# A change to a kernel

A Trainium2 kernel in raw Bass. Each change is traced through the code before it is run; then its result is given, and at the end why.

## The inputs

From the reference program:

~~~python
kernel_name = 'mk_audio_tower_d1_tok_audfeat256_r4_bad35e'
~~~

The reference program's inputs, by name, type and shape:

~~~text
x: float32 [64, 4, 256]
L0_tok_W1: float32 [64, 4]
L0_tok_b1: float32 [64]
L0_tok_W2: float32 [64, 64]
L0_tok_b2: float32 [64]
L0_tok_W3: float32 [64, 4]
L0_tok_b3: float32 [64]
L0_tok_W4: float32 [64, 64]
L0_tok_b4: float32 [64]
L0_attn_Wq: float32 [64, 64]
L0_attn_bq: float32 [64]
L0_attn_Wk: float32 [64, 64]
L0_attn_bk: float32 [64]
L0_attn_Wv: float32 [64, 64]
L0_attn_bv: float32 [64]
L0_attn_Wg: float32 [64, 192]
L0_attn_bg: float32 [192]
L0_attn_input_bias: float32 [64]
L0_attn_norm_scale: float32 [64]
L0_ffn_Wr: float32 [64, 8]
L0_ffn_br: float32 [8]
L0_ffn_W1: float32 [8, 64, 64]
L0_ffn_b1: float32 [8, 64]
L0_ffn_g1: float32 [8, 64]
L0_ffn_be1: float32 [8, 64]
L0_ffn_m1: float32 [8, 64]
L0_ffn_v1: float32 [8, 64]
L0_ffn_W2: float32 [8, 64, 64]
L0_ffn_b2: float32 [8, 64]
L0_ffn_g2: float32 [8, 64]
L0_ffn_be2: float32 [8, 64]
L0_ffn_m2: float32 [8, 64]
L0_ffn_v2: float32 [8, 64]
L0_ffn_Wo: float32 [8, 64, 64]
L0_ffn_bo: float32 [8, 64]
~~~

## The kernel

This version passes the check below. Parts that the changes do not touch are left out, as marked.

~~~python
from contextlib import ExitStack
import concourse.bass as bass
from concourse import mybir
F32 = mybir.dt.float32
ALU = mybir.AluOpType
ACT = mybir.ActivationFunctionType
AX_X = mybir.AxisListType.X
P = 128
D = 64
T = 256
NB = 64
GB = 8
SB = GB // 2
G = NB // GB
PC = SB * T
HC = PC // 2
C = 128
CENTER = 56.0
E = 8
LN_EXP, LN, SIGMOID = "natural_log_exp_and_others", "natural_log", "sigmoid_and_others"
EP = E // 2
UW = T + 1
# ... lines 23 to 25 left out
ROWS = ["bq", "bk", "bv", "bgi", "bgf", "bgo", "input_bias", "norm_scale"]
# ... lines 27 to 34 stand in the diff
N_WARM = 14
RMS_SCALE = 2.0 ** 40
def build(nc, x, tok_W1, tok_b1, tok_W2, tok_b2, tok_W3, tok_b3, tok_W4, tok_b4, Wq, bq, Wk, bk, Wv, bv,
          Wg, bg, input_bias, norm_scale, Wr, br, W1, b1, g1, be1, m1, v1, W2, b2, g2, be2, m2, v2, Wo, bo, out):
    with ExitStack() as ctx:
        def sb(name, shape):
            return ctx.enter_context(nc.sbuf_tensor(name, shape, F32))
# ... lines 42 to 49 left out
        w_x = sb("w_x", [P, 2, D])
        w2T = sb("w2T", [P, D])
        w4T = sb("w4T", [P, D])
# ... lines 53 to 70 left out
        decay_ends = sb("decay_ends", [P, G * GB])
# ... lines 72 to 78 stand in the diff
        LF = sb("LF", [P, PC])
        LI = sb("LI", [P, PC])
        EU = sb("EU", [P, PC])
        W = sb("W", [P, PC])
        K = sb("K", [P, PC])
        Q = sb("Q", [P, PC])
        V = sb("V", [P, PC])
        EO = sb("EO", [P, PC])
# ... lines 87 to 92 left out
        HR = sb("HR", [P, PC])
        AT = sb("AT", [P, GB, 3 * C])
        SQL = sb("SQL", [P, PC])
        RSL = sb("RSL", [P, PC])
        wide_f = sb("wide_f", [P, 2])
        wide_i = ctx.enter_context(nc.sbuf_tensor("wide_i", [1, 1], mybir.dt.int32))
        sel = RSL[:, HC:HC + P]
        vk, m_row, mq = SQL[:, 0:HC], SQL[:, HC:PC], RSL[:, 0:HC]
        att_rows = SQL[0:NV, 2 * P:3 * P]
        bn_rows = SQL[0:NBN, P:2 * P]
        w2_raw = RSL[0:D, 0:P]
# ... lines 104 to 110 stand in the diff
        BOW = LF[:, 0:T]
        wb = NN[:, 0:PC].rearrange("p (t c) -> p t c", t=2)
# ... lines 113 to 119 left out
        TBALL = ctx.enter_context(nc.psum_tensor("TB", [P, 2048], F32))
# ... lines 121 to 127 stand in the diff
        def hs(h):
            return slice(HC * h, HC * h + HC)
        def tc(j):
            return slice(512 * j, 512 * j + 512)
        def rowsof(ap, c=T):
            return ap.rearrange("p (n c) -> p n c", c=c)
        def hh(a, h):
            return HH[:, bass.ds(a * PC + HC * h, HC)]
# ... lines 136 to 151 left out
        cleared = sem("cleared")
# ... lines 153 to 164 left out
        rows_out = sem("rows_out")
# ... lines 166 to 172 stand in the diff
            "qe_out", "nn_out", "nq_out", "den_mm", "den_sq", "den_out",
            "at_mm", "at_out", "ut_mm", "ut_out", "av_mm", "tmp_out", "hr_a", "hr_out", "o_h",
            "sqo_out", "rms_mm", "rms_add", "rr_ln", "rr_out", "y_out", "h2_out",
            "l2c_mm", "sq2_out", "var2_mm", "rs2_ln", "rs2_out", "xn2_out", "feat_out",
            "li_out", "m_out", "t1_out", "lf2_out", "fs_out", "cr_out", "one_out")}
        b = {n: sem("b_" + n) for n in (
# ... lines 179 to 190 left out
        def settle(engine, it, mix, att, late):
            if mix:
                engine.wait_ge(s["feat_out"], SB * it)
            if att:
                engine.wait_ge(s["h1_out"], 2 * it)
            if late:
                engine.wait_ge(s["o_h"], 2 * it - 2)
        def plain_pass(engine, turn, prepare=None, again=None):
            engine.wait_ge(wide_ready, 1)
            wide = engine.value_load(wide_i[:, :], min_val=0, max_val=1)
            with engine.If(wide != 0):
# ... lines 202 to 207 left out
                engine.wait_ge(s["feat_out"], 2 * SB * G)
# ... lines 209 to 220 left out
        def _(sp):
# ... lines 222 to 226 left out
            with nc.allow_non_contiguous_dma(reason="weights of 64 x 4"):
                for j in range(4):
                    for i, w in enumerate((tok_W1, tok_W3)):
                        sp.dma_start(w_x[32 * j:32 * j + 4, i, :], w.rearrange("o d -> d o")).then_inc(mix_loaded, 16)
# ... lines 231 to 234 left out
            for i, w in enumerate((Wg[:, D:2 * D], Wg[:, 0:D], Wk, Wq, Wg[:, 2 * D:3 * D], Wv)):
                for h in range(2):
                    sp.dma_start(wproj[half[h], i, :], w).then_inc(att_loaded, 16)
# ... lines 238 to 245 left out
            for g in range(2, G):
                sp.wait_ge(s["fin_mm"], 2 * (g - 1))
# ... lines 248 to 250 left out
            with sp.If(wide != 0):
                for g in range(G, 2 * G):
                    sp.wait_ge(s["fin_mm"], 2 * (g - 1))
# ... lines 254 to 264 left out
        def _(pool):
            nc.gpsimd.memset(ident[:, :], 0.0).then_inc(id_ready, 1)
            pool.wait_ge(id_ready, 1)
            nc.gpsimd.affine_select(out=ident[:, :], in_=ident[:, :], compare_op=ALU.not_equal, fill=1.0, base=0,
# ... lines 269 to 275 stand in the diff
            nc.gpsimd.memset(RESTART[:, :], 1.0).then_inc(cleared, 1)
            nc.gpsimd.memset(feat[:, :], 0.0).then_inc(cleared, 1)
            nc.gpsimd.memset(ones_row[:, :], 1.0).then_inc(cleared, 1)
# ... lines 279 to 290 left out
            for h in range(2):
                pool.dma_start(fw1[half[h], :, :].rearrange("d p (e h) -> d (p e) h", e=2),
                               W1.rearrange("e d h -> d e h")).then_inc(ffn_loaded, 16)
                pool.dma_start(fw2[half[h], :, D * h:D * h + D], w2v[h]).then_inc(ffn_loaded, 16)
                pool.dma_start(fwo[half[h], :, :], wov[h]).then_inc(ffn_loaded, 16)
                pool.dma_start(fwo_sw[half[1 - h], :, :], wov[h]).then_inc(ffn_loaded, 16)
# ... lines 297 to 303 stand in the diff
                a, l = it - 1, it - 2
# ... lines 305 to 315 stand in the diff
                        pool.wait_ge(s["k_out"], 2 * a + h + 1)
                        after(pool, s["nn_out"], 2 * a)
                        for c in range(2):
                            r = slice(2 * h, 2 * h + 2)
                            mm = nc.gpsimd.tensor_tensor(KU3[:, r, (C + 1) * c:(C + 1) * c + C],
                                                         rowsof(K[:, :])[:, r, C * c:C * c + C],
                                                         rowsof(EU[:, :])[:, r, C * c:C * c + C], ALU.mult)
                        mm.then_inc(s["ku_out"], 1)
# ... lines 324 to 332 left out
                    for h in range(2):
                        pool.wait_ge(s["qe_out"], 2 * a + h + 1)
                        pool.wait_ge(s["nn_out"], 2 * a + h + 1)
                        for c in range(2):
                            r = slice(2 * h, 2 * h + 2)
                            v = rowsof(LI[:, :])[:, r, C * c:C * c + C]
                            mm = nc.gpsimd.tensor_tensor(v, NN3[:, r, (C + 1) * c:(C + 1) * c + C], v, ALU.mult)
                        mm.then_inc(s["nq_out"], 1)
                if late:
                    for n in range(SB):
                        pool.wait_ge(s["xn2_out"], 2 * l + n // 2 + 1)
                        pool.wait_ge(s["feat_out"], SB * l + n)
# ... lines 345 to 354 left out
            def clear_feat():
                pool.wait_ge(s["feat_out"], SB * G)
                pool.wait_ge(ahead["h2"], 2 * N_AHEAD)
                nc.gpsimd.memset(feat[:, :], 0.0).then_inc(feat_cleared, 1)
                nc.gpsimd.memset(U3[:, :, 0:1], 0.0).then_inc(feat_cleared, 1)
# ... lines 360 to 367 left out
        def _(act):
# ... lines 369 to 371 left out
            for r, i, v in ((4, 0, tok_b1), (5, 0, tok_b2), (4, 1, tok_b3), (5, 1, tok_b4), (6, 1, tok_b4)):
                for j in range(4):
# ... lines 374 to 393 stand in the diff
                        act.wait_ge(ahead["l1_mm"], 2 * (done + i) + k + 1)
                        nc.scalar.activation(H1[i % 2][:, k, :], TB[k][:, :], ACT.Relu,
                                             bias=bn_t[:, 0, i % EP:i % EP + 1]).then_inc(ahead["h1"], 1)
                if i > 0:
                    j = i - 1
                    for k in range(2):
                        act.wait_ge(ahead["l2_mm"], 2 * (done + j) + k + 1)
                        nc.scalar.activation(H2_AHEAD[j][:, k, :], TB[2 + k][:, :], ACT.Relu,
                                             bias=t2_pos[:, k, j % EP:j % EP + 1]).then_inc(ahead["h2"], 1)
            def turn(it, mix, att, late, plain=False):
                a, l = it - 1, it - 2
                gm, ga, gl = (it - G, a - G, l - G) if plain else (it, a, l)
                last = not plain and it == G
# ... lines 407 to 409 left out
                if att:
# ... lines 411 to 413 left out
                    for h in range(2):
                        act.wait_ge(s["lnc_mm"], 2 * a + h + 1)
                        nc.scalar.activation(SQ[:, hs(h)], QB[h][:, :], ACT.Square).then_inc(s["sq_out"], 1)
                if last:
                    ahead_step(0)
                if late:
                    after(act, s["rms_add"], 2 * l)
                    for h in range(2):
# ... lines 422 to 428 stand in the diff
                        nc.scalar.activation(SQL[:, hs(h)], HR[:, hs(h)], ACT.Square).then_inc(s["sqo_out"], 1)
                if last_late:
                    ahead_step(5)
# ... lines 432 to 441 left out
                    nc.scalar.preload_act_table_set(SIGMOID)
# ... lines 443 to 449 stand in the diff
                        nc.scalar.activation(SQ[:, hs(h)], QB[h][:, :], ACT.Sigmoid, bias=neg_bf)\
                            .then_inc(s["f_sig"], 1)
                    for h in range(2):
                        act.wait_ge(s["proj_mm"], 12 * a + 2 + h + 1)
# ... lines 454 to 460 stand in the diff
                        act.wait_ge(s["proj_mm"], 12 * a + 6 + h + 1)
                        nc.scalar.activation(Q[:, hs(h)], QB[2 + h][:, :], ACT.Identity, bias=col("bq"))\
                            .then_inc(s["q_out"], 1)
# ... lines 464 to 470 stand in the diff
                        nc.scalar.activation(EO[:, hs(h)], QB[h][:, :], ACT.Sigmoid, bias=col("bgo"))\
# ... lines 472 to 476 left out
                if late and not att:
# ... lines 478 to 483 left out
                if att or late:
                    nc.scalar.preload_act_table_set(LN_EXP)
                if late:
                    for h in range(2):
                        act.wait_ge(s["rr_ln"], 2 * l + h + 1)
                        nc.scalar.activation(RSL[:, hs(h)], RSL[:, hs(h)], ACT.Exp, scale=-0.5)\
                            .then_inc(s["rr_out"], 1)
# ... lines 491 to 497 stand in the diff
                    after(act, s["ku_out"], 2 * a)
# ... lines 499 to 503 left out
                    nc.scalar.activation(CARRY3[:, :, C:C + 2], rowsof(RS[:, :])[:, :, C - 1:C].to_broadcast([P, SB, 2]),
                                         ACT.Exp, scale=0.5).then_inc(s["lam_out"], 1)
                if att and plain:
                    act.wait_ge(s["lf2_out"], a - G + 1)
                    nc.scalar.activation(RS[:, :], LF[:, :], ACT.Exp).then_inc(s["fs_out"], 1)
                    for h in range(2):
# ... lines 510 to 520 stand in the diff
                        nc.scalar.activation(W[:, hs(h)], W[:, hs(h)], ACT.Exp, scale=-1.0, bias=CENTER)\
                            .then_inc(s["et_out"], 1)
# ... lines 523 to 529 stand in the diff
                        nc.scalar.activation(LF[:, hs(h)], QB[h][:, :], ACT.Identity).then_inc(s["ut_out"], 1)
                if late:
                    for h in range(2):
                        act.wait_ge(s["var2_mm"], 2 * l + h + 1)
                        nc.scalar.activation(RSL[:, hs(h)], QB[h][:, :], ACT.Ln, bias=TOK_EPS).then_inc(s["rs2_ln"], 1)
                    for h in range(2):
                        act.wait_ge(s["rs2_ln"], 2 * l + h + 1)
# ... lines 537 to 543 stand in the diff
                        act.wait_ge(s["av_mm"], SB * a + n + 1)
                        nc.scalar.activation(SQ[:, C * n:C * n + C], QB[n][:, C:2 * C], ACT.Identity,
                                             scale=CARRY3[:, n, C:C + 1]).then_inc(s["tmp_out"], 1)
                if mix:
                    for h in range(2):
                        act.wait_ge(s["fin_mm"], 2 * it + h + 1)
                        nc.scalar.activation(hh(gm, h), TB[h][:, :], ACT.Relu).then_inc(s["h1_out"], 1)
# ... lines 551 to 575 left out
            nc.scalar.activation(WM[1][half[0], :, :], WM[0][half[1], :, :], ACT.Identity).then_inc(b["ws_out"], 1)
# ... lines 577 to 583 left out
        def _(pe):
# ... lines 585 to 587 left out
            pe.wait_ge(mix_loaded, 16 * N_MIX)
# ... lines 589 to 595 stand in the diff
                    for c in range(2):
                        down = c ^ ((k + 1) % 2 if j % 2 else 0)
# ... lines 598 to 607 stand in the diff
                                      start=True, stop=False)
                from_x(it, k, range(4))
            def project(a, p, pair, freed, count):
                for h in range(2):
                    pe.wait_ge(s[freed], count + h)
                    for r in range(2):
                        mm = pe.matmul(QB[pair + h][half[r ^ h], :], wproj[half[r], p, :], XC[half[r], hs(h)],
                                       start=True, stop=True)
                    mm.then_inc(s["proj_mm"], 1)
            def center(bank, h, src, done):
                for r in range(2):
                    mm = pe.matmul(bank[half[r ^ h], :], center_mat[half[r], D * r:D * r + D], src[half[r], :],
                                   start=True, stop=True)
                mm.then_inc(done, 1)
            def scores(a, n):
                for c, w in ((0, T), (1, C)):
                    for k in range(2):
                        bank, f = QB[SCORE_PAIR[n] + k], T * n + C * c
                        mm = pe.matmul(bank[:, T * c:T * c + w], K[half[k], f:f + C], Q[half[k], f:f + w],
                                       start=True, stop=True)
                mm.then_inc(s["at_mm"], 1)
# ... lines 629 to 634 left out
            def values(a, n, late):
                l = a - 1
                pe.wait_ge(s["at_out"], GB * a + GB)
                pe.wait_ge(s["ut_out"], 2 * a + min(n + 1, 2))
                if late:
                    pe.wait_ge(s["rs2_ln" if n < 2 else "xn2_out"], 2 * l + n % 2 + 1)
                for c, w in ((0, T), (1, C)):
                    for k in range(2):
                        mm = pe.matmul(QB[n][half[k], T * c:T * c + w],
                                       LF[:, C * (2 * n + c) + D * k:C * (2 * n + c) + D * k + D],
# ... lines 645 to 656 stand in the diff
                        mm = pe.matmul(TB[h][half[k], :], w_x[32 * j:32 * j + XR, 1, :], X[32 * j:32 * j + XR, it % 2, :],
                                       start=False, stop=True)
                    mm.then_inc(s["fin_mm"], 1)
            def experts_in(t, banks, done):
                for k in range(2):
                    F, r = t // EP, k ^ (t // EP % 2)
                    pe.matmul(banks[k][:, :], fw1[half[r], t % EP, :], XN2[half[r], HC * F:HC * F + HC],
                              start=True, stop=True)\
                        .then_inc(done, 1)
            def experts_mid(t, banks, done):
                for k in range(2):
                    for e in range(2):
                        mm = pe.matmul(banks[k][half[e ^ k], :], fw2[half[e], t % EP, D * e:D * e + D],
                                       H1[t % 2][half[e], k, :], start=True, stop=True)
                    mm.then_inc(done, 1)
            def ahead_step(i, done=0):
                if i < N_AHEAD:
                    after(pe, ahead["h1"], 2 * (done + i))
                    experts_in(i, TB[0:2], ahead["l1_mm"])
                if i > 0:
                    j = i - 1
                    pe.wait_ge(ahead["h1"], 2 * (done + j) + 2)
                    after(pe, ahead["h2"], 2 * (done + j))
                    experts_mid(j, TB[2:4], ahead["l2_mm"])
            def turn(it, mix, att, late, plain=False):
                a, l = it - 1, it - 2
                gm, ga, gl = (it - G, a - G, l - G) if plain else (it, a, l)
                last = not plain and it == G
                last_late = not plain and it == G + 1
                X_BANKS, Y_BANKS = QB[0:2], QB[2:4]
# ... lines 687 to 691 left out
                if att:
                    for h in range(2):
                        if not plain and a:
                            pe.wait_ge(s["hr_out"], SB * (a - 1) + h + 1)
                        pe.wait_ge(s["h1_out"], 2 * a + h + 1)
# ... lines 697 to 699 left out
                if late:
                    for h in range(2):
                        pe.wait_ge(s["nq_out"], 2 * l + h + 1)
                        if not plain:
                            pe.wait_ge(s["hr_out"], SB * l + 2 + h + 1)
# ... lines 705 to 740 left out
                if att and not plain:
                    pe.wait_ge(s["at_out"], GB * a + 2)
# ... lines 743 to 750 left out
                if mix:
                    layer(it, 5)
                if att:
                    if not plain:
                        pe.wait_ge(s["at_out"], GB * a + 4)
                        scores(a, 3)
                        pe.wait_ge(s["at_out"], GB * a + 6)
# ... lines 758 to 773 stand in the diff
                        for c in range(4):
                            mm = pe.transpose(X_BANKS[h][:, C * c:C * c + C],
                                              V[:, HC * h + C * c:HC * h + C * c + C], ident[:, :])
                        mm.then_inc(s["ut_mm"], 1)
                if late:
                    means(X_BANKS, SQL, "var2_mm", [("sq2_out", 2 * l + 1)] + ([("ut_out", 2 * a + 1)] if att else []))
                if mix:
# ... lines 781 to 814 left out
            plain_pass(pe, turn, wait_cleared, ahead_step)
            pe.wait_ge(s["feat_out"], SB * G)
# ... lines 817 to 822 left out
            for t in range(2):
                pe.wait_ge(b["wb"], t + 1)
                for p in range(EP):
                    mm = pe.matmul(TB[p][:, P * t:P * t + P], wb[:, t, P * p:P * p + P], ident[:, :],
                                   start=True, stop=True)
            mm.then_inc(b["w_mm"], 1)
            for t in range(2):
                mm = pe.transpose(QB[2][0:E, P * t:P * t + P], wn[:, t, :], ident[:, :])
            mm.then_inc(b["wt_mm"], 1)
            pe.wait_ge(b["w_out"], 1)
            def bias_out():
# ... lines 834 to 836 left out
                for p in range(EP):
                    mm = pe.matmul(QB[3][:, 0:T], fwo_t[:, p, :], WM[0][:, p, :], start=False, stop=(p == EP - 1))
                mm.then_inc(b["bo_mm"], 1)
# ... lines 840 to 848 left out
            def l3(t):
# ... lines 850 to 854 left out
                for k in range(2):
                    mm = pe.matmul(QB[0][half[k], :], (fwo, fwo_sw)[k][:, p, :], src[:, k, :],
                                   start=(p == 0), stop=(p == EP - 1))
                if p == EP - 1:
                    mm.then_inc(b["l3_mm"], 1)
            def turn_out(F):
                pe.wait_ge(b["res"], F + 1)
                after(pe, b["tr_out"], 2 * F)
                for n in range(2):
                    for r in range(2):
                        mm = pe.transpose(QB[1][:, P * (2 * n + r):P * (2 * n + r) + P],
                                          RES[F % 2][:, T * n + r:T * n + T:2], ident[:, :])
                mm.then_inc(b["tr_mm"], 1)
# ... lines 868 to 883 left out
        def _(dve):
            nc.vector.memset(X[:, :, :], 1.0).then_inc(x_ones, 1)
            for m, v in ((mean_mat, 1.0 / D), (sum_mat, 1.0)):
                for h in range(2):
                    nc.vector.memset(m[half[h], D * h:D * h + D], v).then_inc(mats, 1)
                    nc.vector.memset(m[half[h], D * (1 - h):D * (1 - h) + D], 0.0).then_inc(mats, 1)
            dve.wait_ge(mats, 8)
            dve.wait_ge(id_ready, 2)
            nc.vector.tensor_tensor(center_mat[:, :], ident[:, :], mean_mat[:, :], ALU.subtract).then_inc(mats, 1)
# ... lines 893 to 915 stand in the diff
                    nc.vector.tensor_tensor(AT[:, SB * k + n, :], QB[SCORE_PAIR[n] + k][:, 0:3 * C], causal[:, :],
                                            ALU.mult).then_inc(s["at_out"], 1)
            def forget_sum(a, h):
                dve.wait_ge(s["lf_out"], 2 * a + h + 1)
                nc.vector.tensor_tensor_scan(RS[:, hs(h)], RESTART[:, :], LF[:, hs(h)], 0.0, ALU.mult, ALU.add)\
                    .then_inc(s["f_scan"], 1)
            def turn(it, mix, att, late, plain=False):
                a, l = it - 1, it - 2
                gm, ga, gl = (it - G, a - G, l - G) if plain else (it, a, l)
# ... lines 925 to 931 stand in the diff
                        dve.wait_ge(s["rs_out"], 2 * a + h + 1)
# ... lines 933 to 939 stand in the diff
                        .then_inc(s["den_out"], 1)
                if att:
                    if not plain:
                        after(dve, s["av_mm"], SB * a)
                    for h in range(2):
                        dve.wait_ge(s["f_sig"], 2 * a + h + 1)
# ... lines 946 to 952 stand in the diff
                    after(dve, s["ku_out"], 2 * a)
                    for h in range(2):
                        dve.wait_ge(s["proj_mm"], 12 * a + 4 + h + 1)
# ... lines 956 to 962 stand in the diff
                    dve.wait_ge(s["xn2_out"], 2 * l)
                    dve.wait_ge(s["den_out"], l + 1)
                    for h in range(2):
                        dve.wait_ge(s["rms_mm"], 2 * l + h + 1)
                        nc.vector.tensor_tensor(RSL[:, hs(h)], QB[h][:, :], DEN[:, hs(h)], ALU.add)\
# ... lines 968 to 974 left out
                    dve.wait_ge(s["xn_out"], 2 * a + 2)
# ... lines 976 to 982 stand in the diff
                    dve.wait_ge(s["w_out"], SB * a)
                    nc.vector.tensor_copy(rowsof(STEP[:, :])[:, :, C:C + 1], rowsof(RS[:, :])[:, :, C - 1:C])\
                        .then_inc(s["step_out"], 1)
                    for h in range(2):
                        dve.wait_ge(s["i_out"], 2 * a + h + 1)
                        nc.vector.scalar_tensor_tensor(out=LI[:, hs(h)], in0=LI[:, hs(h)], scalar=10.0,
                                                       in1=RS[:, hs(h)], op0=ALU.mult, op1=ALU.subtract)\
                            .then_inc(s["au_out"], 1)
                    masks(a, 1)
                    masks(a, 2)
# ... lines 993 to 999 stand in the diff
                    if not plain:
                        after(dve, s["ut_mm"], 2 * a)
                    for h in range(2):
                        dve.wait_ge(s["eu_out"], 2 * a + h + 1)
                        dve.wait_ge(s["proj_mm"], 12 * a + 10 + h + 1)
                        nc.vector.scalar_tensor_tensor(out=V[:, hs(h)], in0=QB[h][:, :], scalar=col("bv"),
# ... lines 1006 to 1011 stand in the diff
                                                       in1=hh(gl, h), op0=ALU.mult, op1=ALU.add)\
                            .then_inc(s["h2_out"], 1)
                if att and not plain:
# ... lines 1015 to 1017 left out
                    for n in range(SB):
# ... lines 1019 to 1021 left out
                    dve.wait_ge(s["w_out"], SB * a + SB)
# ... lines 1023 to 1029 stand in the diff
                    else:
                        dve.wait_ge(s["lam_out"], a + 1)
                    after(dve, s["nq_out"], 2 * a)
                    for h in range(2):
                        dve.wait_ge(s["ku_out"], 2 * a + h + 1)
                        r = slice(2 * UW * h, 2 * UW * h + 2 * UW)
                        nc.vector.tensor_tensor_scan(NN[:, r], CARRY[:, r], KU[:, r], 0.0, ALU.mult, ALU.add)\
                            .then_inc(s["nn_out"], 1)
                if late:
                    for h in range(2):
                        dve.wait_ge(s["rs2_out"], 2 * l + h + 1)
# ... lines 1041 to 1047 stand in the diff
                    if late:
                        dve.wait_ge(s["y_out"], 2 * l + 2)
                    for n in range(SB):
                        dve.wait_ge(s["tmp_out"], SB * a + n + 1)
                        nc.vector.scalar_tensor_tensor(out=HR3[:, n, C:T], in0=SQ[:, C * n:C * n + C],
                                                       scalar=CARRY3[:, n, C:C + 1], in1=QB[n][:, T:T + C],
                                                       op0=ALU.mult, op1=ALU.add).then_inc(s["hr_a"], 1)
                        nc.vector.tensor_copy(HR3[:, n, 0:C], QB[n][:, 0:C]).then_inc(s["hr_out"], 1)
                if att:
                    for h in range(2):
                        dve.wait_ge(s["s2_out"], 2 * a + h + 1)
                        if not plain:
                            dve.wait_ge(s["hr_out"], SB * a + 2 * h + 2)
                            dve.wait_ge(s["hr_a"], SB * a + 2 * h + 2)
                        nc.vector.tensor_tensor(HR[:, hs(h)], HR[:, hs(h)], EO[:, hs(h)], ALU.mult)\
                            .then_inc(s["o_h"], 1)
            def plain_gates(a):
                p = a - G
                nc.vector.tensor_scalar(LI[:, :], LI[:, :], 10.0, None, ALU.mult).then_inc(s["li_out"], 1)
# ... lines 1067 to 1072 left out
                dve.wait_ge(s["m_out"], SB * p + SB)
# ... lines 1074 to 1076 left out
                nc.vector.tensor_tensor(rowsof(LF[:, :])[:, :, 1:T], rowsof(LF[:, :])[:, :, 1:T],
                                        rowsof(W[:, :])[:, :, 0:T - 1], ALU.add).then_inc(s["t1_out"], 1)
# ... lines 1079 to 1083 left out
                for c in range(2):
                    nc.vector.tensor_copy(CARRY3[:, :, (C + 1) * c + 1 - c:(C + 1) * c + C],
                                          rowsof(RS[:, :])[:, :, C * c + 1 - c:C * c + C]).then_inc(s["cr_out"], 1)
# ... lines 1087 to 1089 left out
                nc.vector.memset(HR[:, :], 0.0).then_inc(hr_cleared, 1)
            def plain_values(a, ga):
                for h in range(2):
                    with dve.Fori(0, D) as j:
# ... lines 1094 to 1101 left out
                        nc.vector.tensor_tensor(vk, QB[0][:, :], V[:, hs(h)], ALU.mult).then_inc(rec, 1)
                        dve.wait_ge(rec, J * REC + 3)
                        for n in range(2):
                            q = slice(T * n, T * n + T)
                            nc.vector.tensor_tensor_scan(m_row[:, q], RS[:, HC * h + T * n:HC * h + T * n + T],
                                                         vk[:, q], 0.0, ALU.mult, ALU.add).then_inc(rec, 1)
                        dve.wait_ge(rec, J * REC + 5)
                        nc.vector.tensor_tensor(mq, m_row, QB[1][:, :], ALU.mult).then_inc(rec, 1)
                        dve.wait_ge(rec, J * REC + 6)
                        nc.vector.tensor_tensor(HR[:, hs(h)], HR[:, hs(h)], mq, ALU.add).then_inc(rec, 1)
# ... lines 1112 to 1118 left out
            nc.vector.tensor_scalar(neg_bf, col("bgf"), -1.0, None, ALU.mult).then_inc(derived, 1)
            nc.vector.tensor_scalar(bias_i, col("bgi"), col("input_bias"), 0.1, ALU.add, ALU.mult).then_inc(derived, 1)
# ... lines 1121 to 1123 left out
            nc.vector.tensor_scalar(wproj[:, 0, :], wproj[:, 0, :], -1.0, None, ALU.mult).then_inc(wf_neg, 1)
# ... lines 1125 to 1128 left out
            for i, (gn, bn, mn) in enumerate((("g1", "b1", "m1"), ("g2", "b2", "m2"))):
                nc.vector.tensor_tensor(bn_s[:, i, :], bn_s[:, i, :], bn_cols(gn), ALU.mult).then_inc(bn_ready, 1)
                nc.vector.tensor_tensor(bn_t[:, i, :], bn_cols(bn), bn_cols(mn), ALU.subtract).then_inc(bn_ready, 1)
            dve.wait_ge(bn_ready, 4)
            nc.vector.tensor_tensor(bn_t[:, :, :], bn_t[:, :, :], bn_s[:, :, :], ALU.mult).then_inc(bn_ready, 1)
# ... lines 1134 to 1137 left out
            for e in range(2):
                for k in range(2):
                    nc.vector.tensor_copy(t2_pos[half[e ^ k], k, :], bn_t[half[e], 1, :]).then_inc(t2_ready, 1)
            dve.wait_ge(t2_ready, 4)
            nc.vector.tensor_scalar(t2_neg[:, :, :], t2_pos[:, :, :], -1.0, None, ALU.mult).then_inc(t2_ready, 1)
            dve.wait_ge(ffn_loaded, 16 * N_FFN)
            dve.wait_ge(rows_rs, 1)
            nc.vector.tensor_tensor(v_rows, v_rows, g_rows, ALU.mult).then_inc(rows_out, 1)
            dve.wait_ge(rows_out, 1)
            for i, w in enumerate((fw1, fw2)):
                w = w[:, :, :].rearrange("q p c -> q (p c)")
                nc.vector.tensor_tensor(w, w, v_rows[:, 512 * i:512 * i + 512], ALU.mult).then_inc(folded, 1)
            for p in range(EP):
                mm = nc.vector.tensor_scalar(fwo_t[:, p, :].rearrange("q (t d) -> q t d", t=2),
                                             fwo[:, p, :].unsqueeze(1).to_broadcast([P, 2, D]),
                                             bn_t[:, 1, p:p + 1], None, ALU.mult)
            mm.then_inc(folded, 1)
            nc.vector.tensor_scalar(wr[:, :], wr[:, :], 1.0 / NB, None, ALU.mult).then_inc(bn_ready, 1)
# ... lines 1156 to 1171 left out
            nc.vector.tensor_scalar(wmx, wmx, -1.0, None, ALU.mult).then_inc(b["nmx"], 1)
# ... lines 1173 to 1188 left out
            nc.vector.tensor_copy(WM[1][half[1], :, :], WM[0][half[0], :, :]).then_inc(b["ws_out"], 1)
            dve.wait_ge(b["ws_out"], 2)
            def weigh(t):
# ... lines 1192 to 1195 left out
                for k in range(2):
# ... lines 1197 to 1200 left out
                    nc.vector.scalar_tensor_tensor(out=rowsof(v[:, k, :]), in0=rowsof(bank[k] if bank else v[:, k, :]),
                                                   scalar=t2_neg[:, k, t % EP:t % EP + 1],
                                                   in1=WM[k][:, t % EP, :].unsqueeze(1).to_broadcast([P, 2, T]),
                                                   op0=op, op1=ALU.mult).then_inc(b["hw"], 1)
# ... lines 1205 to 1251 left out
~~~

## The check

Each version is built for the chip and then run in the instruction-level simulator with its race detector on. The run must end, and the outputs must be finite and agree with the reference within bounds. A version can fail by a data race, a semaphore race, a deadlock, NaN or inf, wrong values, a read of memory that it has not written, or a refusal by the build. The simulator fills memory that was never written with NaN and refuses most reads of bytes that still belong to an earlier tile.

## Change 1, to the kernel above

~~~diff
--- before.py
+++ after.py
@@ -27,8 +27,11 @@
 BN_ROWS = ["b1", "g1", "be1", "m1", "v1", "b2", "g2", "be2", "m2", "v2"]
 NV, NBN = len(ROWS), len(BN_ROWS) * EP
 MIX_DONE = ((1, 2),) + tuple((k, k) for k in range(3, 10))
+RELUS_A = ((2, 0),) * 4 + ((2, 3, 0, 1),) * 2 + ((2, 0),) * 2
+RELUS_D = ((3, 1),) * 4 + ((), ()) + ((3, 1),) * 2
 SCORE_PAIR = (2, 2, 0, 2)
 PAIRS = ((2, 3), (0, 1))
+PAIR_OF = (1, 1, 0, 0)
 XR = 7
 WIDEST = 138.0
 TINY = 2.0 ** -60
@@ -72,7 +75,7 @@
         X = sb("X", [P, 2, 512])
         H2X = sb("H2X", [P, 4 * PC])
         U = sb("U", [P, GB * UW])
-        UF = sb("UF", [P, GB * UW])
+        H2S = sb("H2S", [P, 2 * PC])
         SQ = sb("SQ", [P, PC])
         XC = sb("XC", [P, PC])
         RS = sb("RS", [P, PC])
@@ -104,7 +107,7 @@
         w4_raw = RSL[0:D, P:2 * P]
         g_rows, v_rows = XN2[:, 6 * PC:7 * PC], XN2[:, 7 * PC:8 * PC]
         H1 = [U[:, PC * i:PC * i + PC].rearrange("p (s c) -> p s c", s=2) for i in range(2)]
-        H2 = [UF[:, PC * i:PC * i + PC].rearrange("p (s c) -> p s c", s=2) for i in range(2)]
+        H2 = [H2S[:, PC * i:PC * i + PC].rearrange("p (s c) -> p s c", s=2) for i in range(2)]
         H2_AHEAD = [H2X[:, PC * i:PC * i + PC] for i in range(4)] + [EU[:, :], STEP[:, :], RS[:, :]]
         H2_AHEAD = [v.rearrange("p (s c) -> p s c", s=2) for v in H2_AHEAD]
         WM = [AT[:, 0:4, 0:T], AT[:, 4:8, 0:T]]
@@ -121,7 +124,6 @@
         TB = [TBALL[:, 512 * j:512 * j + 512] for j in range(4)]
         QB = [ctx.enter_context(nc.psum_tensor(f"QB{j}", [P, 512], F32)) for j in range(4)]
         U3 = U[:, :].rearrange("p (n c) -> p n c", c=UW)
-        UF3 = UF[:, :].rearrange("p (n c) -> p n c", c=UW)
         KU3, NN3, CARRY3 = (v[:, :].rearrange("p (n c) -> p n c", c=UW) for v in (KU, NN, CARRY))
         HR3 = HR[:, :].rearrange("p (n c) -> p n c", c=T)
         half = [slice(0, D), slice(D, P)]
@@ -166,7 +168,7 @@
         t2_ready = sem("t2_ready")
         folded = sem("folded")
         s = {n: sem(n) for n in (
-            "mix_mm", "relu_a", "relu_d", "uf_a", "uf_d", "fin_mm", "h1_out",
+            "mix_mm", "relu_a", "relu_d", "fin_mm", "h1_out",
             "lnc_mm", "sq_out", "var_mm", "rs_ln", "rs_out", "xn_out",
             "proj_mm", "f_sig", "z_out", "i_out", "k_out", "q_out", "o_out", "lg_out", "lf_out",
             "f_scan", "step_out", "au_out", "w_out", "kept", "eu_out", "lam_out", "u_out", "ku_out", "et_out", "s2_out",
@@ -269,7 +271,6 @@
                                     pattern=[[-1, P]], channel_multiplier=1).then_inc(id_ready, 1)
             nc.gpsimd.memset(fw2[:, :, :], 0.0).then_inc(w_cleared, 1)
             nc.gpsimd.memset(U3[:, :, 0:1], 0.0).then_inc(cleared, 1)
-            nc.gpsimd.memset(UF[:, :], 0.0).then_inc(cleared, 1)
             nc.gpsimd.memset(KU[:, :], 0.0).then_inc(cleared, 1)
             nc.gpsimd.memset(STEP[:, :], 0.0).then_inc(cleared, 1)
             nc.gpsimd.memset(CARRY[:, :], 1.0).then_inc(cleared, 1)
@@ -297,7 +298,7 @@
                 pool.dma_start(wr[half[h], :], Wr).then_inc(ffn_loaded, 16)
                 pool.dma_start(bo_w[:, D * h:D * h + D], bo).then_inc(ffn_loaded, 16)
             pool.dma_start(br_row[:, :], br.rearrange("(a e) -> a e", a=1)).then_inc(ffn_loaded, 16)
-            pool.wait_ge(cleared, 8)
+            pool.wait_ge(cleared, 7)
             nc.gpsimd.memset(CARRY3[:, :, 0:1], 0.0).then_inc(pads, 1)
             nc.gpsimd.memset(rowsof(RESTART[:, :], C)[:, :, 0:1], 0.0).then_inc(pads, 1)
             def turn(it, att, late, plain=False):
@@ -305,11 +306,6 @@
                 gl = l - G if plain else l
                 if plain:
                     settle(pool, it, False, att, late)
-                if late:
-                    for h in range(2):
-                        pool.wait_ge(s["rr_out"], 2 * l + h + 1)
-                        nc.gpsimd.tensor_tensor(RSL[:, hs(h)], HR[:, hs(h)], RSL[:, hs(h)], ALU.mult)\
-                            .then_inc(s["y_out"], 1)
                 if att:
                     for h in range(2):
                         pool.wait_ge(s["eu_out"], 2 * a + h + 1)
@@ -374,20 +370,11 @@
                     act.dma_start(w_x[32 * j + r:32 * j + r + 1, i, :], v.rearrange("(a d) -> a d", a=1))\
                         .then_inc(mix_loaded, 16)
             nc.scalar.preload_act_table_set(LN_EXP)
-            def relu(it, k, pairs):
-                for p in pairs:
-                    j = PAIRS[p][0]
-                    act.wait_ge(s["mix_mm"], 9 * it + MIX_DONE[k][p])
+            def relu(it, k):
+                for j in RELUS_A[k]:
+                    act.wait_ge(s["mix_mm"], 9 * it + MIX_DONE[k][PAIR_OF[j]])
                     nc.scalar.activation(U3[:, 2 * j:2 * j + 2, 1:UW], rowsof(TB[j]), ACT.Relu)\
                         .then_inc(s["relu_a"], 1)
-            def last_relu(it, pairs):
-                for p in pairs:
-                    j = PAIRS[p][0]
-                    act.wait_ge(s["mix_mm"], 9 * it + 9)
-                    nc.scalar.activation(UF3[half[0], 2 * j:2 * j + 2, 1:T], rowsof(TB[j])[half[0], :, 0:T - 1],
-                                         ACT.Relu).then_inc(s["uf_a"], 1)
-                    nc.scalar.activation(UF3[half[1], 2 * j:2 * j + 2, 0:T - 1],
-                                         rowsof(TB[j])[half[1], :, T - 2::-1], ACT.Relu).then_inc(s["uf_a"], 1)
             def ahead_step(i, done=0):
                 if i < N_AHEAD:
                     for k in range(2):
@@ -422,7 +409,7 @@
                         act.wait_ge(s["den_mm"], 2 * l + h + 1)
                         nc.scalar.activation(DEN[:, hs(h)], QB[2 + h][:, :], ACT.Square).then_inc(s["den_sq"], 1)
                 if mix:
-                    relu(it, 0, (0, 1))
+                    relu(it, 0)
                 if late:
                     for h in range(2):
                         act.wait_ge(s["o_h"], 2 * l + h + 1)
@@ -443,7 +430,7 @@
                 if last:
                     ahead_step(1)
                 if mix:
-                    relu(it, 1, (0, 1))
+                    relu(it, 1)
                 if att:
                     for h in range(2):
                         act.wait_ge(s["proj_mm"], 12 * a + h + 1)
@@ -454,7 +441,7 @@
                         nc.scalar.activation(LI[:, hs(h)], QB[2 + h][:, :], ACT.Tanh, bias=bias_i, scale=0.1)\
                             .then_inc(s["i_out"], 1)
                 if mix:
-                    relu(it, 2, (0, 1))
+                    relu(it, 2)
                 if att:
                     after(act, s["qe_out"], 2 * a)
                     for h in range(2):
@@ -464,7 +451,7 @@
                 if last:
                     ahead_step(2)
                 if mix:
-                    relu(it, 3, (0, 1))
+                    relu(it, 3)
                 if att:
                     for h in range(2):
                         act.wait_ge(s["proj_mm"], 12 * a + 8 + h + 1)
@@ -491,7 +478,7 @@
                 if last_late:
                     ahead_step(6)
                 if mix:
-                    relu(it, 4, (0, 1))
+                    relu(it, 4)
                 if last:
                     ahead_step(3)
                 if att and not plain:
@@ -510,11 +497,7 @@
                         act.wait_ge(s["au_out"], 2 * a + h + 1)
                         nc.scalar.activation(EU[:, hs(h)], LI[:, hs(h)], ACT.Exp).then_inc(s["eu_out"], 1)
                 if mix:
-                    relu(it, 5, (0, 1))
-                if late:
-                    for h in range(2):
-                        act.wait_ge(s["l2c_mm"], 2 * l + h + 1)
-                        nc.scalar.activation(SQL[:, hs(h)], QB[2 + h][:, :], ACT.Square).then_inc(s["sq2_out"], 1)
+                    relu(it, 5)
                 if att and not plain:
                     act.wait_ge(s["kept"], a + 1)
                     for h in range(2):
@@ -523,7 +506,11 @@
                 if last:
                     ahead_step(4)
                 if mix:
-                    relu(it, 6, (0, 1))
+                    relu(it, 6)
+                if late:
+                    for h in range(2):
+                        act.wait_ge(s["l2c_mm"], 2 * l + h + 1)
+                        nc.scalar.activation(SQL[:, hs(h)], QB[2 + h][:, :], ACT.Square).then_inc(s["sq2_out"], 1)
                 if att and not plain:
                     for h in range(2):
                         act.wait_ge(s["ut_mm"], 2 * a + h + 1)
@@ -537,7 +524,7 @@
                         nc.scalar.activation(RSL[:, hs(h)], RSL[:, hs(h)], ACT.Exp, scale=-0.5)\
                             .then_inc(s["rs2_out"], 1)
                 if mix:
-                    last_relu(it, (0, 1))
+                    relu(it, 7)
                 if att and not plain:
                     act.wait_ge(s["lam_out"], a + 1)
                     for n in range(SB):
@@ -589,7 +576,7 @@
             pe.transpose(TB[0][:, 0:D], w2_raw, ident[0:D, 0:D]).then_inc(setup_mm, 1)
             pe.transpose(TB[1][:, 0:D], w4_raw, ident[0:D, 0:D]).then_inc(setup_mm, 1)
             pe.wait_ge(setup_out, 2)
-            pe.wait_ge(cleared, 2)
+            pe.wait_ge(cleared, 1)
             def from_x(it, k, js):
                 for j in js:
                     xj = rowsof(X[32 * j:32 * j + XR - 1, it % 2, :])
@@ -598,10 +585,15 @@
                         mm = pe.matmul(TB[j][half[c], :], w_x[32 * j:32 * j + XR - 1, 0, :],
                                        xj[:, :, ::-1] if down else xj, start=(k == 0), stop=True)
                 mm.then_inc(s["mix_mm"], 1)
+            def relus_done(it, k, banks=range(4)):
+                for name, by_layer in (("relu_a", RELUS_A), ("relu_d", RELUS_D)):
+                    order = by_layer[k]
+                    need = max((i + 1 for i, j in enumerate(order) if j in banks), default=0)
+                    if need:
+                        pe.wait_ge(s[name], it * sum(map(len, by_layer)) + sum(map(len, by_layer[:k])) + need)
             def layer(it, k):
                 for a, b_ in PAIRS:
-                    pe.wait_ge(s["relu_a"], 14 * it + 2 * (k - 1) + PAIRS.index((a, b_)) + 1)
-                    pe.wait_ge(s["relu_d"], 14 * it + 2 * (k - 1) + PAIRS.index((a, b_)) + 1)
+                    relus_done(it, k - 1, (a, b_))
                     for j in (a, b_):
                         for r in range(2):
                             pe.matmul(TB[j][half[r ^ (j % 2)], :], w2T[half[r], :], U3[half[r], 2 * j:2 * j + 2, 0:T],
@@ -645,12 +637,14 @@
                                        AT[:, SB * k + n, T * c:T * c + w], start=True, stop=True)
                 mm.then_inc(s["av_mm"], 1)
             def final(it):
-                pe.wait_ge(s["uf_a"], 4 * it + 4)
-                pe.wait_ge(s["uf_d"], 4 * it + 4)
-                for h in range(2):
-                    for k in range(2):
-                        n = SB * k + 2 * h
-                        pe.matmul(TB[h][half[k], :], w4T[:, :], UF3[:, n:n + 2, 0:T], start=True, stop=False)
+                relus_done(it, 7)
+                for first in (True, False):
+                    for h in range(2):
+                        for k in range(2):
+                            n, down = SB * k + 2 * h, (h + k + (not first)) % 2
+                            u = U3[half[down], n:n + 2, 0:T]
+                            pe.matmul(TB[h][half[k], :], w4T[half[down], :], u[:, :, ::-1] if down else u,
+                                      start=first, stop=False)
                 for h in range(2):
                     for k in range(2):
                         j = 2 * k + h
@@ -758,16 +752,16 @@
                         project(a, 5, 0, "o_out", 2 * a + 1)
                     else:
                         project(a, 5, 0, "o_out", 2 * a + 1)
+                if last:
+                    ahead_step(4)
+                if mix:
+                    layer(it, 6)
                 if late:
                     if att:
                         pe.wait_ge(s["at_out"], GB * a + 8)
                     for h in range(2):
                         pe.wait_ge(s["h2_out"], 2 * l + h + 1)
                         center(Y_BANKS[h], h, hh(gl, h), s["l2c_mm"])
-                if last:
-                    ahead_step(4)
-                if mix:
-                    layer(it, 6)
                 if att and not plain:
                     for h in range(2):
                         pe.wait_ge(s["u_out"], 2 * a + h + 1)
@@ -893,23 +887,13 @@
             for i, (dst, src) in enumerate(((w2T[:, :], TB[0][:, 0:D]), (w4T[:, :], TB[1][:, 0:D]))):
                 dve.wait_ge(setup_mm, i + 1)
                 nc.vector.tensor_copy(dst, src).then_inc(setup_out, 1)
-            dve.wait_ge(cleared, 2)
+            dve.wait_ge(cleared, 1)
             dve.wait_ge(mask_ready, 3)
-            def relu(it, k, pairs):
-                for p in pairs:
-                    j = PAIRS[p][1]
-                    dve.wait_ge(s["mix_mm"], 9 * it + MIX_DONE[k][p])
+            def relu(it, k):
+                for j in RELUS_D[k]:
+                    dve.wait_ge(s["mix_mm"], 9 * it + MIX_DONE[k][PAIR_OF[j]])
                     nc.vector.tensor_scalar(U3[:, 2 * j:2 * j + 2, 1:UW], rowsof(TB[j]), 0.0, None, ALU.max)\
                         .then_inc(s["relu_d"], 1)
-            def last_relu(it, pairs):
-                for p in pairs:
-                    j = PAIRS[p][1]
-                    dve.wait_ge(s["mix_mm"], 9 * it + 9)
-                    nc.vector.tensor_scalar(UF3[half[0], 2 * j:2 * j + 2, 1:T], rowsof(TB[j])[half[0], :, 0:T - 1],
-                                            0.0, None, ALU.max).then_inc(s["uf_d"], 1)
-                    nc.vector.tensor_scalar(UF3[half[1], 2 * j:2 * j + 2, 0:T - 1],
-                                            rowsof(TB[j])[half[1], :, T - 2::-1], 0.0, None, ALU.max)\
-                        .then_inc(s["uf_d"], 1)
             def masks(a, n):
                 dve.wait_ge(s["at_mm"], SB * a + n + 1)
                 for k in range(2):
@@ -925,7 +909,7 @@
                 if plain:
                     settle(dve, it, mix, att, late)
                 if mix:
-                    relu(it, 0, (0, 1))
+                    relu(it, 0)
                 if att:
                     after(dve, s["proj_mm"], 12 * a)
                     for h in range(2):
@@ -933,7 +917,7 @@
                         nc.vector.tensor_tensor(XC[:, hs(h)], QB[h][:, :], RS[:, hs(h)], ALU.mult)\
                             .then_inc(s["xn_out"], 1)
                 if mix:
-                    relu(it, 1, (0, 1))
+                    relu(it, 1)
                 if late:
                     dve.wait_ge(s["den_sq"], 2 * l + 2)
                     nc.vector.tensor_scalar(DEN[:, :], DEN[:, :], 1e-12, RMS_EPS, ALU.max, ALU.mult)\
@@ -946,7 +930,7 @@
                         nc.vector.tensor_scalar(LF[:, hs(h)], QB[h][:, :], neg_bf, None, ALU.add)\
                             .then_inc(s["z_out"], 1)
                 if mix:
-                    relu(it, 2, (0, 1))
+                    relu(it, 2)
                 if att:
                     if not plain:
                         after(dve, s["at_mm"], SB * a)
@@ -956,7 +940,7 @@
                         nc.vector.tensor_scalar(K[:, hs(h)], QB[h][:, :], col("bk"), 1.0 / 8.0, ALU.add, ALU.mult)\
                             .then_inc(s["k_out"], 1)
                 if mix:
-                    relu(it, 3, (0, 1))
+                    relu(it, 3)
                 if att and not plain:
                     masks(a, 0)
                 if late:
@@ -976,7 +960,7 @@
                 if att and not plain:
                     forget_sum(a, 0)
                 if mix:
-                    relu(it, 4, (0, 1))
+                    relu(it, 4)
                 if att and not plain:
                     forget_sum(a, 1)
                     dve.wait_ge(s["f_scan"], 2 * a + 2)
@@ -993,7 +977,7 @@
                 if att and plain:
                     plain_gates(a)
                 if mix:
-                    relu(it, 5, (0, 1))
+                    relu(it, 5)
                 if att and not plain:
                     masks(a, 3)
                 if att:
@@ -1006,6 +990,10 @@
                                                        in1=EU[:, hs(h)], op0=ALU.add, op1=ALU.mult)\
                             .then_inc(s["u_out"], 1)
                 if late:
+                    for h in range(2):
+                        dve.wait_ge(s["rr_out"], 2 * l + h + 1)
+                        nc.vector.tensor_tensor(RSL[:, hs(h)], HR[:, hs(h)], RSL[:, hs(h)], ALU.mult)\
+                            .then_inc(s["y_out"], 1)
                     for h in range(2):
                         dve.wait_ge(s["y_out"], 2 * l + h + 1)
                         nc.vector.scalar_tensor_tensor(out=hh(gl, h), in0=RSL[:, hs(h)], scalar=out_scale,
@@ -1023,7 +1011,7 @@
                     nc.vector.tensor_copy(decay_ends[:, GB * ga:GB * ga + GB].unsqueeze(2),
                                           rowsof(W[:, :], C)[:, :, C - 1:C]).then_inc(s["kept"], 1)
                 if mix:
-                    relu(it, 6, (0, 1))
+                    relu(it, 6)
                 if att:
                     if plain:
                         dve.wait_ge(s["cr_out"], 2 * (a - G) + 2)
@@ -1041,7 +1029,7 @@
                         nc.vector.tensor_tensor(xn2(gl, h), QB[2 + h][:, :], RSL[:, hs(h)], ALU.mult)\
                             .then_inc(s["xn2_out"], 1)
                 if mix:
-                    last_relu(it, (0, 1))
+                    relu(it, 7)
                 if att and plain:
                     plain_values(a, ga)
                 if att and not plain:
~~~

### Trace

1. The diff in order.
- New tables `RELUS_A`, `RELUS_D`, `PAIR_OF`: which of TB0..3 ACT and DVE rectify after each of 8 layers.
- `UF` (GB*UW = 2056 columns) becomes `H2S` (2*PC = 2048); `H2` moves there; `UF3` and semaphores `uf_a`, `uf_d` go.
- Pool: the `UF` memset goes, `cleared` waits drop 8→7 (Pool) and 2→1 (PE, DVE). The y product leaves Pool.
- ACT: `relu(it, k)` by table, `last_relu` becomes `relu(it, 7)`, and the `sq2_out` block moves after `relu(it, 6)`.
- PE: `relus_done`; `layer` uses it; `final` reads U3 with K = 64 matmuls; the `l2c_mm` centring moves after `layer(it, 6)`.
- DVE: the same `relu` change, and the y product is added before `h2_out`.

2. Counts in `relus_done`. ACT per item: 4*2 + 2*4 + 2*2 = 20; DVE: 8 + 0 + 4 = 12.
- it 0, `layer(0,1)`, pair (2,3): order (2,0) needs 1, so `relu_a` ≥ 1; order (3,1) needs 1, so `relu_d` ≥ 1. Pair (0,1): 2 and 2.
- `layer(0,5)` checks k = 4: earlier ACT total 8, order (2,3,0,1): pair (2,3) needs 10, pair (0,1) needs 12. `relu_d` has no entry, so no wait, and no DVE write exists there.
- `layer(0,7)` checks k = 6: ACT 16+1 and 16+2, DVE 8+1 and 8+2.
- `final(0)`: 20 and 12. it 7: 140+20 and 84+12.
One engine makes every increment of each name, in the order counted.

3. Is `MIX_DONE` indexed properly? It has entries 0..7: (1,2), (3,3), ..., (9,9). `PAIR_OF` sends banks 2 and 3 to pair 0, banks 0 and 1 to pair 1, matching `PAIRS`. `relu(it,7)` waits 9*it+9, the old `last_relu` value.

4. Can a rectifier overwrite U while it is read? `relu(it,7)` writes `U3[:, 2*j:2*j+2, 1:UW]`, read by layer 7. The ninth `mix_mm` follows those matmuls; the Trainium skill (TensorE: Matmul & The Clock Gate) states that MATMULs start and complete in program order. Hence their reads are done. Bank 3 passes from DVE (k = 3) to ACT (k = 4) and back (k = 6): layer 4 waits for `relu_d`, and ACT waits for layer 4's `mix_mm`; the return goes the same way through layer 6. Ordered.

5. Does U survive until `final` has read it? Its next writer is `relu(it+1,0)`, which waits 9*(it+1)+1. That increment comes from PE; the call site of `final` and the first layer's are left out. What is printed makes `final` take TB0 and TB1 and make `fin_mm`, on the queue whose next item begins with new `mix_mm`. In the last turn ACT writes H1 over U only after `l1_mm`, again from PE.

6. Does `final` give the old sum? Old UF, half 0: position 0 zero, position p = TB[p-1]. New: U3[0:T], pad 0, the same. Old half 1: position p = TB[T-2-p], position T-1 zero. New: U3 reversed, position p = U3[T-1-p] = TB[T-2-p], position T-1 = pad 0. Equal. `down` runs: first pass (h,k) = (0,0):0, (0,1):1, (1,0):1, (1,1):0; second pass the complement. So every output gets both halves once, `u` reversed exactly for half 1, with `w4T[half[down]]` on matching partitions. n = 0, 4, 2, 6 cover all eight rows.

7. Accumulation bits: `start=first` writes TB[h][half[k]]. The two k of a bank lie in different quadrants, and the Trainium skill (PSUM) puts the clear at bank × quadrants written, so neither start clears the other. The second pass and the w_x matmuls have `start=False` and add. Row tiles: the same bank and quadrant is next written from the other row half four matmuls later, not next to it; neighbours in a bank use different column halves, and different quadrants do not collide by that page. `layer` followed by `from_x` mixes row groups on a bank in the printed code too.

8. Who zeroes U's pad? Pool's `memset(U3[:, :, 0:1])` is the first of the `cleared` increments, so PE and DVE waiting for 1 is enough. Total: U3, KU, STEP, CARRY, RESTART, feat, ones_row = 7, matching the Pool wait. For the second pass `clear_feat` zeroes the pad again. A wait for 8 in omitted lines cannot be judged; none is printed.

9. `H2S` needs no memset: H2 slices are 2 × 1024 columns, filled by the experts before use. It shrinks SBUF by 8 columns.

10. The y product on DVE: `dve.wait_ge(s["rr_out"], 2*l+h+1)`. HR was written by DVE a turn before; ACT's square waits `o_h`, then rms_mm, rms_add, rr_ln and rr_out, so the read of HR is ordered. RSL's writer Exp is ordered by rr_out. The next op still waits `y_out`. SBUF operands at partition 0 are legal for VectorE.

11. Does that wait stall DVE for ever? ACT issues the rr_out Exp before `relu(it,4)`, and DVE reaches y after the `u_out` loop. No part of that ACT chain needs y. Plain pass: `plain_gates` clears HR before y in a turn; would it erase item l? `settle` makes mix wait `feat_out` ≥ SB*it, att wait `h1_out` ≥ 2*it, late wait `o_h` ≥ 2*it-2: items are serial, so att and late cannot share a turn there. The clear for a comes after item a-1 is finished.

12. Moved centring. PE: project 5, `ahead_step(4)`, `layer(it,6)` (needs ACT relu 5), then `at_out` 8 and `h2_out`. ACT: eu_out, relu 5, `kept`, et, ahead 4, relu 6, then l2c_mm. DVE: masks 3, V, y, h2, kept, relu 6. `kept` comes from DVE after h2, which needs eu_out and project 5, both earlier; relu 6 needs layer 6, which precedes centring on PE. No cycle. ut and var2 follow on PE as before, and SQL is written before `means` waits `sq2_out`. QB2 and QB3 stay guarded by `at_out` 8 before, and `values` waits `xn2_out` after.

13. No fault is met on the printed lines. The riskiest new access is `final` reading U itself while the next item will rewrite it; the closing line is `relu`'s wait on `mix_mm` 9*it + MIX_DONE. A residual doubt is omitted lines that use the old `cleared` count. The forecast is that the version passes.

Verdict before the run: it passes the check (chance of passing: 87 in 100).

### Result

The version failed with a data race.

~~~text
PsumBankConflict: PSUM bank conflict (core 0): PE WRITE(TB) and the earlier PE WRITE(TB) both use PSUM bank 0, partitions 0-31, and nothing orders them: the earlier instruction is PE instruction #137 and engine PE is only synchronized with PE instructions through #136. PSUM collision: two Tensor Engine matmuls from different row tiles (stationary operands at SBUF partitions 0 and 64, tiling mode 64x64) write the same PSUM bank quadrant (partitions 0-63 and 0-63) without ordering. The PE array runs different row tiles of one tiling mode concurrently; on trn2 this is NRT error 1004 (PSUM_COLLISION) at 4 or more fp32 columns per matmul and silently wrong sums at 1-2 columns.
Prior Instruction I-3588 :  PE Matmult wait:S[relu_d]>=12 out=[dt.float32@TB_set:[[2048, 64], [1, 512]]] in=[dt.float32@U_set:[[2056, 64], [257, 2], [1, 256]], dt.float32@w4T_set:[[64, 64], [1, 64]]] start_tensor_calc=True stop_tensor_calc=False tile_size=(64, 64) tile_position=(0, 0) 
Current Instruction I-3592 :  PE Matmult out=[dt.float32@TB_set:[[2048, 64], [1, 512]]] in=[dt.float32@U_set+131839:[[2056, 64], [257, 2], [-1, 256]], dt.float32@w4T_set+4096:[[64, 64], [1, 64]]] start_tensor_calc=False stop_tensor_calc=False tile_size=(64, 64) tile_position=(64, 0) 
~~~

## Trying a fix

Both instructions are PE matmuls in `final`. The earlier, I-3588 (#137), waits `relu_d` >= 12, so it is item 0, first pass, h=0, k=0, `down`=0: tile_position (0, 0), TB bank 0, `half[0]`. Four matmuls later I-3592 is the second pass on the same output with `down`=1: tile_position (64, 0), U read backwards. The change split one K=128 matmul into these two 64x64 row tiles, and no semaphore stands between them. PE is ordered only through #136, since `relus_done` covers layer 7. Queue order and spacing do not order row tiles. A repair must complete the first pass before the second. One increment on its last matmul, waited for by PE, covers all four outputs. Printed `project`, `center` and `experts_mid` write each quadrant once per call.

~~~diff
--- before.py
+++ after.py
@@ -169,5 +169,5 @@
         folded = sem("folded")
         s = {n: sem(n) for n in (
-            "mix_mm", "relu_a", "relu_d", "fin_mm", "h1_out",
+            "mix_mm", "relu_a", "relu_d", "fin_half", "fin_mm", "h1_out",
             "lnc_mm", "sq_out", "var_mm", "rs_ln", "rs_out", "xn_out",
             "proj_mm", "f_sig", "z_out", "i_out", "k_out", "q_out", "o_out", "lg_out", "lf_out",
@@ -644,6 +644,9 @@
                             n, down = SB * k + 2 * h, (h + k + (not first)) % 2
                             u = U3[half[down], n:n + 2, 0:T]
-                            pe.matmul(TB[h][half[k], :], w4T[half[down], :], u[:, :, ::-1] if down else u,
-                                      start=first, stop=False)
+                            mm = pe.matmul(TB[h][half[k], :], w4T[half[down], :], u[:, :, ::-1] if down else u,
+                                           start=first, stop=False)
+                    if first:
+                        mm.then_inc(s["fin_half"], 1)
+                        pe.wait_ge(s["fin_half"], it + 1)
                 for h in range(2):
                     for k in range(2):
~~~

The wait for `fin_half` >= it + 1 holds the second pass until the first pass has completed, in both banks. Each item makes one increment, and PE alone makes and awaits it, so no cycle arises; `fin_mm` already counts `it` on through the plain pass. Two semaphores went and one comes. The w_x matmuls follow in another tiling mode, as `from_x` follows `layer`. The main risk is a second fault behind this one, in the moved blocks or omitted lines. Chance of passing: 85 in 100.

The patched version passed the check.

The passing run confirms that a wait between the passes of `final` answers the race, and that nothing behind it fails the check; the patched version was not run on a chip. The patch cures the fault and keeps the change's two 64-row passes. It gives up any overlap between them: one wait for the last matmul holds `h = 0` back for `h = 1` too. The rule asks for less than completing the whole first pass, as the text before the patch has it: each output's second write has only to wait for the first write to that output. The printed lines show no other place to mend.

## Why change 1 failed

The deciding rule is in the message and in the Trainium skill (PSUM): different row tiles of one tiling mode must be synchronised by software when they write one bank and quadrant. TensorE's program order does not count.

Before the change, `w4T[:, :]` with `UF3[:, n:n + 2, 0:T]` used all 128 rows in one matmul per output, so there was no second row tile to order.

The effect on a chip is unclear. The page measures error 1004 for such writes in one bank and quadrant at 4 or more columns. Here, however, other matmuls stand between the pair, one of them on the same tile (64, 0), and the skill also states that matmuls complete in order. Whether these writes overlap in time was not measured.

The trace in hindsight. Step 7 went wrong. It found the exact pair: "the same bank and quadrant is next written from the other row half four matmuls later, not next to it". It then closed the question on distance, as if four places on the queue ordered two row tiles. Its remark on different quadrants covered only matmuls that are neighbours in a bank, and this pair has another write to the bank between its two. Step 13 carries the miss on: "No fault is met on the printed lines" is false, since the fault stands in the printed `final`.

The same step leaned on `layer` followed by `from_x` in the passing code. That pair does not carry over: `layer` uses 64-row tiles and `from_x` takes six rows at `32 * j`, so they differ in tiling mode, while both passes of `final` are 64x64. Within `layer`, `half[r ^ (j % 2)]` ties each quadrant of a bank to one row half, in every layer. `center` does so with `half[r ^ h]`.

The counts in step 2, the mirrored sum in step 6 and the seven `cleared` increments in step 8 hold, and the patched version passed with all of them unchanged.

To carry over. When two TensorE writes from different row tiles of one tiling mode reach the same bank and quadrant, as the two halves of a split full-height matmul do here, look for a wait or an explicit drain that holds the later write until the earlier one has completed. Issue order, even with several matmuls between, does not satisfy the rule for different row tiles.
